# A change to a kernel

A Trainium2 kernel in raw Bass. Each change is traced through the code before it is run; then its result is given, and at the end why.

## The inputs

From the reference program:

~~~python
kernel_name = 'mk_seq_postln_d2_jaxref_r8_f1b02a'
~~~

The reference program's inputs, by name, type and shape:

~~~text
L0_attn_x: float32 [4, 1024, 128]
L0_attn_mask: int32 [4, 256]
L0_attn_Wq: float32 [128, 128]
L0_attn_bq: float32 [128]
L0_attn_Wk: float32 [128, 128]
L0_attn_bk: float32 [128]
L0_attn_Wv: float32 [128, 128]
L0_attn_bv: float32 [128]
L0_attn_Wo: float32 [128, 128]
L0_attn_bo: float32 [128]
L0_ffn_Wq: float32 [128, 2560]
L0_ffn_Wkv: float32 [128, 5120]
L0_ffn_Ws: float32 [128, 40]
L0_ffn_Wd: float32 [128, 40]
L0_ffn_Wo: float32 [64, 640]
L1_attn_Wq: float32 [128, 128]
L1_attn_bq: float32 [128]
L1_attn_Wk: float32 [128, 128]
L1_attn_bk: float32 [128]
L1_attn_Wv: float32 [128, 128]
L1_attn_bv: float32 [128]
L1_attn_Wo: float32 [128, 128]
L1_attn_bo: float32 [128]
L1_ffn_w_r: float32 [128, 1]
L1_ffn_b_r: float32 [1]
L1_ffn_W1: float32 [128, 512]
L1_ffn_b1: float32 [512]
L1_ffn_W2: float32 [512, 128]
L1_ffn_b2: float32 [128]
~~~

## The kernel

This version passes the check below. Parts that the changes do not touch are left out, as marked.

~~~python
import concourse.bass as bass
from concourse import mybir
from contextlib import ExitStack, nullcontext
F32 = mybir.dt.float32
F32R = mybir.dt.float32r
BF16 = mybir.dt.bfloat16
I32 = mybir.dt.int32
ALU = mybir.AluOpType
ACT = mybir.ActivationFunctionType
AX = mybir.AxisListType
P = 128
B, T, D = 4, 1024, 128
# ... lines 13 to 19 left out
    def __init__(self, eng, sem, base=0):
        self.eng, self.sem, self.base, self.n = eng, sem, base, 0
# ... lines 22 to 52 left out
        st.link(nc.vector.scalar_tensor_tensor(rs[:, :], half_step, 1.5, rs[:, :], ALU.add, ALU.mult))
        yield
    for half in range(2):
        for t in range(4 * half, 4 * half + 4):
            st.done(nc.vector.tensor_scalar(out[:, t, :], y[:, t, :], mv[:, t, 0:1], rs[:, t:t + 1],
                                            ALU.subtract, ALU.mult))
        yield
def layer_norm(nc, st, y, out, stats, mv, rs, tmp):
    st.settle()
    for _ in layer_norm_parts(nc, st, y, out, stats, mv, rs, tmp):
        pass
LN_PARTS = 8
LN_STEPS = 3 * NT + 3 + 9
class Signals:
    def __init__(self, nc):
        self.nc, self.held, self.handles = nc, ExitStack(), []
    def names(self, tag):
        def sem(name):
            self.handles.append(self.held.enter_context(self.nc.semaphore(tag + name)))
            return self.handles[-1]
        return sem
    def clear(self, eng):
        numbers = sorted(handle.num for handle in self.handles)
        first = 0
        for n in range(1, len(numbers) + 1):
            if n == len(numbers) or numbers[n] != numbers[n - 1] + 1:
                eng.sem_clear(range(numbers[first], numbers[n - 1] + 1))
                first = n
    def release(self):
        self.held.close()
class Programs:
    def sync(self, body):
        self.sync_body = body
    def gpsimd(self, body):
        self.gpsimd_body = body
    def scalar(self, body):
        self.scalar_body = body
    def tensor(self, body):
        self.tensor_body = body
    def vector(self, body):
        self.vector_body = body
SAFE_LOW, SAFE_HIGH = 1e-18, 1e18
def only_if(eng, flag):
    return eng.If(eng.value_load(flag[0:1, 2:3], min_val=0, max_val=1))
def safe_parts(nc, dve, judged, recips, ok, good):
    nc.vector.tensor_scalar(ok, recips, SAFE_LOW, None, ALU.is_ge).then_inc(judged, 1)
    yield
    dve.wait_ge(judged, 1)
    nc.vector.scalar_tensor_tensor(ok, recips, SAFE_HIGH, ok, ALU.is_le, ALU.mult).then_inc(judged, 1)
    yield
    dve.wait_ge(judged, 2)
    nc.vector.reduce_sum(good[:, 0:1], ok, AX.X).then_inc(judged, 1)
def turn_counts(nc, pe, judged, good, ident, row):
    pe.wait_ge(judged, 3)
    nc.tensor.matmul(row, good[:, 0:1], ident[:, :], start=True, stop=True).then_inc(judged, 1)
def raise_flag(nc, dve, judged, row, total, count, flag):
    dve.wait_ge(judged, 4)
    nc.vector.reduce_sum(total[0:1, 0:1], row, AX.X).then_inc(judged, 1)
    dve.wait_ge(judged, 5)
    nc.vector.tensor_scalar(flag, total[0:1, 0:1], float(count), None, ALU.is_lt).then_inc(judged, 1)
    dve.wait_ge(judged, 6)
class ExpertFront:
    NH, E, DH, TOP = 8, 5, 64, 3
    NG = 2 * NH
    HALF_W = 3 * DH // 2 * E
    GATE_STEPS = 2 + 4 + 2 * (E - 1) + 4 + 1 + 4
    HALVES = ((0, HALF), (HALF, T))
    def __init__(self, nc, ctx, signals, I, tag):
        NH, E, NG = self.NH, self.E, self.NG
        self.nc, self.I, self.tag = nc, I, tag
        held = lambda name, shape: ctx.enter_context(nc.sbuf_tensor(tag + name, shape, F32))
        self.picked, self.xT = held("picked", [P, 2, NT, NH * E]), held("xT", [P, T])
        self.base = self.end = nc.sbuf_base
        sb, sem = self.place, signals.names(tag)
        self.w = sb("w", [P, 2, 2, 2, self.HALF_W], F32R)
        self.raw_w = sb("raw_w", [P, 2, self.HALF_W])
        self.wg = sb("wg", [P, NG * E])
        self.xh, self.xl = sb("xh", [P, 2, T], F32R), sb("xl", [P, 2, T], F32R)
        self.gate = sb("gate", [P, NT, NG * E])
        self.g15 = sb("g15", [P, 2, NT, NH, 3, E])
# ... lines 133 to 138 stand in the diff
        size = 2 if dt == BF16 else 4
        for n in shape[1:]:
            size *= n
        self.end += -(-size // 32) * 32
        return tensor.ap()
    def load_gates(self, sp):
        at = self.NH * self.E
        sp.dma_start(self.wg[:, 0:at], self.I["L0_ffn_Ws"]).then_inc(self.w_in, 16)
        sp.dma_start(self.wg[:, at:], self.I["L0_ffn_Wd"]).then_inc(self.w_in, 16)
    def load_weights(self, sp, n, h):
# ... lines 149 to 156 stand in the diff
        self.nc.gpsimd.tensor_tensor(self.w[:, par, 1, :, :], self.raw_w[:, :, :], self.w[:, par, 0, :, :].bitcast(F32), ALU.subtract).then_inc(self.w_low, 1)
    def zero_beats(self):
        self.nc.gpsimd.memset(self.beats[:, :, :, :], 0.0).then_inc(self.clear, 1)
    def exps(self, r, bank):
        return self.nc.scalar.activation(self.gate[:, 4 * r:4 * r + 4, :], bank[:, 0:4 * self.NG * self.E].rearrange("p (t c) -> p t c", t=4), ACT.Exp, scale=-1.0)
    def split_high(self, b):
        for lo, hi in self.HALVES:
            self.nc.scalar.copy(self.xh[:, b % 2, lo:hi], self.xT[:, lo:hi]).then_inc(self.x_high, 1)
    def split_low(self, dve, b):
        for r, (lo, hi) in enumerate(self.HALVES):
            dve.wait_ge(self.x_high, 2 * b + r + 1)
            self.nc.vector.tensor_tensor(self.xl[:, b % 2, lo:hi], self.xT[:, lo:hi], self.xh[:, b % 2, lo:hi].bitcast(F32), ALU.subtract).then_inc(self.x_low, 1)
    def gate_parts(self, dve, b, shares_done=None):
        nc, gate, beats, mask, picked = self.nc, self.gate, self.beats, self.mask, self.picked
        NH, E, NG, DH = self.NH, self.E, self.NG, self.DH
        st = Steps(dve, self.steps, self.GATE_STEPS * b)
        gb = gate[:, :, :]
        st.done(nc.vector.tensor_scalar(gb, gb, 1.0, None, ALU.add))
        yield
        st.settle_apart()
        for t in range(0, NT, 2):
            st.done(nc.vector.reciprocal(gb[:, t:t + 2, :], gb[:, t:t + 2, :]))
            yield
        st.settle()
        g = gb.rearrange("p t (g e) -> p (t g) e", e=E)
        for e in range(E):
            for lo, hi, op in ((0, e, ALU.is_ge), (e + 1, E, ALU.is_gt)):
                if lo < hi:
                    st.done(nc.vector.tensor_tensor(beats[:, :, e, lo:hi], g[:, :, lo:hi], g[:, :, e:e + 1].broadcast_to([P, NT * NG, hi - lo]), op))
                    yield
        st.settle()
        for c in range(0, NT * NG, NT * NG // 4):
            some = slice(c, c + NT * NG // 4)
            st.done(nc.vector.reduce_sum(mask[:, some, :], beats[:, some, :, :], AX.X))
            yield
        st.settle()
        st.done(nc.vector.tensor_scalar(mask[:, :, :], mask[:, :, :], float(self.TOP), None, ALU.is_lt))
        yield
        st.settle()
        m = mask[:, :, :].rearrange("p (t s g) e -> p t s (g e)", t=NT, s=2)
        if shares_done is not None:
            dve.wait_ge(*shares_done)
        st.done(nc.vector.tensor_copy(picked[:, b % 2, :, :], m[:, :, 1, :]))
        yield
        by_head = lambda a: a.rearrange("p t (h e) -> p t h e", e=E)
        gs, gd = by_head(gb[:, :, 0:NH * E]), by_head(gb[:, :, NH * E:])
        laid = self.g15[:, b % 2, :, :, :, :]
        for j in (1, 2):
            st.done(nc.vector.tensor_tensor(laid[:, :, :, j, :], gs, by_head(m[:, :, 0, :]), ALU.mult))
            yield
        st.done(nc.vector.scalar_tensor_tensor(laid[:, :, :, 0, :], gd, float(DH) ** -0.5, by_head(m[:, :, 1, :]), ALU.mult, ALU.mult))
        st.settle()
        assert st.n == self.GATE_STEPS, st.n
def linear_into(nc, x_dram, out, ps, ident, I, place, signals, front):
    ctx = ExitStack()
    with ctx:
        sb = lambda name, shape, dt=F32: ctx.enter_context(nc.sbuf_tensor("a_" + name, shape, dt))
        sem = signals.names("a_")
        NJ = HD + 1
        SPENT = 4 * (4 * T + (B - 1) * NT * D)
        sb("hole", [P, (front.end - front.base - SPENT) // 4])
        relu, expo = sb("relu", [P, 2, T]), sb("expo", [P, 2, T])
        xs = sb("xs", [P, B * NT, D])
        wq, wk, wo = (sb(n, [P, D]) for n in ("wq", "wk", "wo"))
        wv = sb("wv", [P, HD, D])
        bq, bk, bv = sb("bq", [P, 1]), sb("bk", [P, 1]), sb("bv", [P, HD])
        bo_all = sb("bo_all", [P, D])
        sel, heads, spread = sb("sel", [P, HD, P]), sb("heads", [P, H]), sb("spread", [H, D])
        xT = sb("xT", [P, 2, T])
        q, k = sb("q", [P, 2, T]), sb("k", [P, 2, T])
        kv, scan, qscan = sb("kv", [P, 3, T]), sb("scan", [P, 3, T]), sb("qscan", [P, 3, T])
        den, share = sb("den", [P, NT * H]), sb("share", [P, NT * H])
        share_rows = sb("share_rows", [H, T])
        rden, vals = sb("rden", [P, T]), sb("vals", [P, T])
        xb, y = sb("xb", [P, 2, NT, D]), sb("y", [P, NT, D])
        stats, mv, rs, shift = sb("stats", [P, NT, 6]), sb("mv", [P, NT, 2]), sb("rs", [P, NT]), sb("shift", [P, NT])
        tmp = sb("tmp", [P, 2, NT])
        x_in = [sem(f"x_in{b}") for b in range(B)]
        ident_in, qk_in, sel_in, v_in, o_in, ones_rdy = map(sem, ("ident_in", "qk_in", "sel_in", "v_in", "o_in", "ones"))
        filled, used_act, used_dve = map(sem, ("filled", "used_act", "used_dve"))
# ... lines 237 to 270 left out
        def _(sp):
# ... lines 272 to 288 left out
            front.load_gates(sp)
            for n in range(2):
                front.load_weights(sp, n, n)
        @block.gpsimd
        def _(pool):
# ... lines 294 to 313 left out
            def scaled_scan(b, j):
# ... lines 315 to 318 left out
                elif s >= 3:
                    pool.wait_ge(acc_ps, b * HD + (j - 3 if j > 3 else j - 2))
                nc.gpsimd.tensor_tensor(qscan[:, s % 3, :], scan[:, s % 3, :], q[:, b % 2, :], ALU.mult).then_inc(qs_rdy, 1)
            for b in range(B):
                for j in range(NJ):
# ... lines 324 to 328 left out
                    if j == 7 and b in (1, 2):
                        front.low_weights(pool, b - 1, b - 1)
                    if j == 4 and b == B - 1:
                        pool.wait_ge(q_rdy, 2 * B)
                        front.zero_beats()
        @block.scalar
        def _(act):
            nc.scalar.preload_act_table(ACT.Exp)
            def piece(n, kind, b, half):
# ... lines 338 to 343 left out
                elif kind in ("q", "k"):
# ... lines 345 to 352 left out
                elif kind == "turn_next":
                    nc.scalar.copy(front.xT[:, cols], bank).then_inc(used_act, 1)
                elif kind == "gates":
# ... lines 356 to 358 left out
                    front.exps(half, bank).then_inc(used_act, 1)
                elif kind == "turn_share":
                    nc.scalar.copy(share_rows[:, cols], bank[0:H, :]).then_inc(used_act, 1)
                elif kind == "spread":
# ... lines 363 to 371 left out
            for b in range(B):
                for j in range(NJ):
# ... lines 374 to 376 left out
                    if j == 6 and b in (1, 2):
                        front.high_weights(act, b - 1, b - 1)
                    if j == 4 and b == B - 1:
                        act.wait_ge(*reads(index["turn_next", b, 1]))
                        front.split_high(0)
# ... lines 382 to 384 left out
        def _(pe):
            def piece(n, kind, b, half):
# ... lines 387 to 394 left out
                elif kind in ("q", "k"):
# ... lines 396 to 399 left out
                elif kind == "turn_next":
# ... lines 401 to 404 left out
                elif kind == "gates":
                    pe.wait_ge(*reads(index["turn_next", b, half]))
                    if half == 0:
                        pe.wait_ge(front.w_in, 16 * 2)
                    for j in range(4):
                        t = 4 * half + j
                        last = nc.tensor.matmul(bank[:, j * front.NG * front.E:(j + 1) * front.NG * front.E], front.xT[:, t * P:(t + 1) * P], front.wg[:, :], start=True, stop=True)
                elif kind == "den":
# ... lines 413 to 415 left out
                elif kind == "turn_share":
# ... lines 417 to 420 left out
                elif kind == "spread":
                    pe.wait_ge(*reads(index["turn_share", b, half]))
                    last = nc.tensor.matmul(bank, spread[:, :], share_rows[:, half * HALF:(half + 1) * HALF], start=True, stop=True)
                elif kind == "project":
# ... lines 425 to 465 left out
        def _(dve):
# ... lines 467 to 539 left out
            for b in range(B):
                for j in range(NJ):
# ... lines 542 to 557 left out
                    if j == 5 and b == B - 1:
                        front.split_low(dve, 0)
                        dve.wait_ge(*reads(index["gates", b, 1]))
                        dve.wait_ge(front.clear, 1)
                        gates = front.gate_parts(dve, 0)
# ... lines 563 to 579 left out
def switch_attention(nc, x, kept, ps, ident, I, place, signals, past, front, lead, recips, with_max, tag):
    NH, E, DH, TOP = 8, 5, 64, 3
    ED = E * DH
    U = 2 * NT
    HD2 = DH // 2
    HALF_W = 3 * HD2 * E
# ... lines 586 to 589 left out
    with ctx:
        sb = lambda name, shape, dt=F32: ctx.enter_context(nc.sbuf_tensor(tag + name, shape, dt))
        sem = signals.names(tag)
        out = x
        ready = front is not None
        if not ready:
            front = ExpertFront(nc, ctx, signals, I, tag)
        sb("front", [P, (front.end - front.base) // 4])
        w, wg, xh, xl, g15, picked, xT = front.w, front.wg, front.xh, front.xl, front.g15, front.picked, front.xT
        gated = sb("gated", [P, 2, 2, HALF_W])
# ... lines 600 to 619 left out
        if with_max:
            mx, neg_max = sb("mx", [P, NT]), sb("neg_max", [1, T])
            max_ps, max_rdy, neg_ps, neg_rdy = map(sem, ("max_ps", "max", "neg_ps", "neg"))
        w_in, w_low, clear, x_low, steps = front.w_in, front.w_low, front.clear, front.x_low, front.steps
        wo_in, x_kept = sem("wo_in"), sem("x_kept")
        xT_ps, xT_sb, gate_ps, gate_exp = map(sem, ("xT_ps", "xT_sb", "gate_ps", "gate_exp"))
        proj_ps, mult, tok_rdy = map(sem, ("proj_ps", "mult", "tok_rdy"))
        turn_ps, high_rdy, k_low, q_low = map(sem, ("turn_ps", "high", "k_low", "q_low"))
        swapped = [sem("swapped0"), sem("swapped1")]
        score_ps, exp_rdy, pv_done, psum_rdy = map(sem, ("score_ps", "exp", "pv", "psum_rdy"))
        sum_sb, sumT_ps = map(sem, ("sum_sb", "sumT_ps"))
        acc_sb, sum_ps, recip_rdy, accT_ps, o_rdy = map(sem, ("acc_sb", "sum_ps", "recip_rdy", "accT_ps", "o_rdy"))
        share_rdy, zT_ps, zT_sb, y_rdy = map(sem, ("share_rdy", "zT_ps", "zT_sb", "y_rdy"))
        z_rdy = [sem("z_rdy0"), sem("z_rdy1")]
        norm_steps = sem("norm_steps")
        moments, newton, normed, z_last = map(sem, ("moments", "newton", "normed", "z_last"))
        proj_b = [ps[:, 0, :], ps[:, 1, :], ps[:, 6, :], ps[:, 7, :]]
        turn_b, acc_b = ps[:, 2, :], ps[:, 3, :]
        last_b = [ps[:, 2 + k, :] for k in range(6)] + [ps[:, k, :] for k in range(4)]
        sum_b = ps[:, 1, 0:2 * P]
        score_b = [ps[:, i:i + 2, :].rearrange("p a n -> p (a n)") for i in (4, 6)]
        MULT0, TOK0, EXP0, PV0, PSUM0, SUM0 = 2, 2, 2, 4, NT - 1, 2
        ACC0 = ACCT0 = SUMT0 = O0 = SHARE0 = Z0 = ZT0 = 1
        SHARES = NT * E
        MOMENT_STEPS, NEWTON_STEPS = 2 * NT + 2, 14
        GATE_STEPS = front.GATE_STEPS
        OUT_STEPS = 10
        Z_COPIES = 8
        WAYS = len(proj_b)
        def picked_of(b, h):
            return picked[:, b % 2, :, h * E:(h + 1) * E]
        def batches(eng, body):
            for b in range(B):
                body(b, b == 0, b == B - 1)
        def run_periods(eng, period):
            def batch(b, first, last):
                for h in range(NH):
                    period(b * NH + h, b, h, h % 2,
                           before=(b - 1, NH - 1) if h == 0 else (b, h - 1),
                           ahead=(h + 2) % NH,
                           start=first and h == 0,
                           has_next=not (last and h == NH - 1),
                           projecting=not (last and h >= NH - 2),
                           splitting=not (last and h + 3 >= NH),
                           slots=slots_of(b, h, first, last),
                           norm_last=not first,
                           gates_next=not last)
            batches(eng, batch)
        def lead_pieces(n, p):
            return () if lead is None else lead.AT.get((n - (B * NH - 2), p), ())
        def last_z(half):
            return probs[:, 2 * half:2 * half + 2, :].rearrange("p a n -> p (a n)")[:, 0:3 * HALF].rearrange("p (k n) -> p k n", k=3)
        def last_y(half):
            return psum[:, half, 0:HALF]
        SLOTS = ("2A", "2B", "3A", "3B")
        def slots_of(b, h, first, last):
            if h == 0 and not last:
                return {slot: ("prepare", b + 1, k) for k, slot in enumerate(SLOTS)}
            if 1 <= h <= 3 and not first:
                return {slot: ("out", b - 1, k) for slot, k in zip(SLOTS, range(4 * (h - 1), min(4 * h, OUT_STEPS)))}
            return {}
        def copies_before(b, k):
            return Z_COPIES * b + k - k // 5
        block = ctx.enter_context(place)
        @block.sync
        def _(sp):
            if kept is not None:
                sp.dma_start(kept[:, :, :], x[:, :, :]).then_inc(x_kept, 16)
            if not ready:
                front.load_gates(sp)
                for n in range(2):
                    front.load_weights(sp, n, n)
            for e in range(E):
                at = DH * (e % 2)
                sp.dma_start(wo[at:at + DH, e // 2, :], I["L0_ffn_Wo"][:, e * D:(e + 1) * D]).then_inc(wo_in, 16)
            front.load_weights(sp, 2, 2)
            def swap_keys(n):
                sp.wait_ge(k_low, n + 1)
                for at in (0, DH):
                    other = DH - at
# ... lines 700 to 709 stand in the diff
                sp.wait_ge(proj_ps, U * B * NH)
                sp.wait_ge(tok_rdy, TOK0 + NT * B * NH)
                lead.load(sp)
                lead.lay_first(sp)
        @block.gpsimd
        def _(pool):
            if past is not None:
                past.clear(pool)
            pool.sem_inc(psum_rdy, PSUM0)
            for half in range(2):
                pool.sem_inc(z_rdy[half], Z0)
            nc.gpsimd.memset(ones[:, :], 1.0).then_inc(clear, 1)
            if not ready:
                front.zero_beats()
            def add_probs(n, par, i):
                pool.wait_ge(exp_rdy, EXP0 + NT * n + i + 1)
                if i == 1:
                    pool.wait_ge(sum_ps, SUM0 + n - 1)
                    prev = probs[:, 0, :]
                else:
                    pool.wait_ge(psum_rdy, PSUM0 + (NT - 1) * n + i - 1)
                    prev = psum[:, par, :]
                nc.gpsimd.tensor_tensor(psum[:, par, :], prev, probs[:, i % 4, :], ALU.add).then_inc(psum_rdy, 1)
            def add_share(half, n, b, h):
                pool.wait_ge(share_rdy, SHARE0 + SHARES * n + SHARES // 2 * (half + 1))
                if h == 0:
                    pool.sem_inc(z_rdy[half], 1)
                    return
                pool.wait_ge(z_rdy[half], Z0 + n)
                some = slice(half * (NT // 2), (half + 1) * (NT // 2))
                zf, sf = (a.rearrange("p t e d -> p (t e d)") for a in (z[b % 2][:, some, :, :], share[:, some, :, :]))
                nc.gpsimd.tensor_tensor(zf, zf, sf, ALU.add).then_inc(z_rdy[half], 1)
            def period(n, b, h, par, before, ahead, start, has_next, projecting, splitting, slots, norm_last, gates_next):
                for i in range(1, NT):
                    add_probs(n, par, i)
                    if i == 3 and norm_last and h == 6:
# ... lines 746 to 752 stand in the diff
            def inverse_roots(b):
                pool.wait_ge(moments, MOMENT_STEPS * (b + 1))
                st = Steps(pool, newton, NEWTON_STEPS * b)
                var, half_step = tmp[:, 0, :], tmp[:, 1, :]
                for _ in range(3):
                    st.link(nc.gpsimd.tensor_tensor(half_step, rs[:, :], rs[:, :], ALU.mult))
                    st.link(nc.gpsimd.tensor_tensor(half_step, half_step, var, ALU.mult))
                    st.link(nc.gpsimd.tensor_scalar(half_step, half_step, -0.5, 1.5, ALU.mult, ALU.add))
                    st.link(nc.gpsimd.tensor_tensor(rs[:, :], half_step, rs[:, :], ALU.mult))
                st.link(nc.gpsimd.tensor_tensor(shift[:, :], mv[:, :, 0], rs[:, :], ALU.mult))
                st.done(nc.gpsimd.tensor_scalar(shift[:, :], shift[:, :], -1.0, None, ALU.mult))
                assert st.n == NEWTON_STEPS, st.n
            for n in range(2 if ready else 0, 3):
                front.low_weights(pool, n, n % 2)
            run_periods(pool, period)
            add_share(1, B * NH - 2, B - 1, NH - 2)
            if lead is not None:
                pool.wait_ge(proj_ps, U * B * NH)
                pool.wait_ge(tok_rdy, TOK0 + NT * B * NH)
                lead.values(pool)
                pool.wait_ge(pv_done, PV0 + NT * B * NH)
        @block.scalar
        def _(act):
            nc.scalar.preload_act_table(ACT.Exp)
            act.sem_inc(exp_rdy, EXP0)
            act.sem_inc(acc_sb, ACC0)
            act.sem_inc(share_rdy, SHARE0)
            def high_weights(n, par):
                if not (isinstance(n, int) and n < 2):
                    act.wait_ge(proj_ps, U * (n - 1))
                front.high_weights(act, n, par)
            def turned_x(b, r):
                act.wait_ge(xT_ps, 2 * b + r + 1)
                if r == 0 and not (isinstance(b, int) and b == 0):
                    act.wait_ge(x_low, 2 * b)
                    act.wait_ge(normed, NT * max(b - 2, 0))
                lo, hi = HALVES[r]
                nc.scalar.copy(xT[:, lo:hi], turn_b).then_inc(xT_sb, 1)
            def gate_exps(b, r):
                act.wait_ge(gate_ps, 2 * b + r + 1)
                if not (isinstance(b, int) and b == 0):
                    act.wait_ge(steps, GATE_STEPS * b)
                front.exps(r, turn_b).then_inc(gate_exp, 1)
            def split_x(b):
                act.wait_ge(xT_sb, 2 * b + 2)
                if b >= 2:
                    act.wait_ge(proj_ps, U * NH * (b - 1))
                front.split_high(b)
            def copy_keys(n, par):
                act.wait_ge(turn_ps, 2 * n + 1)
                nc.scalar.copy(kk[:, par, 0, 0, :], turn_b).then_inc(high_rdy, 1)
            def copy_queries(n, par):
                act.wait_ge(turn_ps, 2 * n + 2)
                nc.scalar.copy(qq[:, par, 0, :], turn_b).then_inc(high_rdy, 1)
            def copy_acc(n):
                act.wait_ge(pv_done, PV0 + NT * (n + 1))
                act.wait_ge(accT_ps, ACCT0 + n)
                nc.scalar.copy(acc[:, :], acc_b).then_inc(acc_sb, 1)
            def gated_share(n, b, h, ts):
                if ts[0] == 0:
                    act.wait_ge(o_rdy, O0 + n + 1)
                    if h == 0:
                        act.wait_ge(zT_ps, ZT0 + OUT_STEPS * max(b - 1, 0))
                if ts[0] % 4 == 0:
                    act.wait_ge(z_rdy[ts[0] // 4], Z0 + n)
                for t in ts:
                    dst = z[b % 2][:, t, :, :] if h == 0 else share[:, t, :, :]
                    for e in range(E):
                        nc.scalar.activation(dst[:, e, :], o[:, t, :], ACT.Copy, scale=picked[:, b % 2, t, h * E + e:h * E + e + 1]).then_inc(share_rdy, 1)
            def copy_sums(n):
                act.wait_ge(sum_ps, SUM0 + n + 1)
                act.wait_ge(sumT_ps, SUMT0 + n)
                nc.scalar.copy(sums, sum_b).then_inc(sum_sb, 1)
            def finish_norm(b):
                if kept is not None and b == 0:
                    act.wait_ge(x_kept, 16)
                act.wait_ge(newton, NEWTON_STEPS * (b + 1))
                for t in range(NT):
                    nc.scalar.activation(out[:, b * NT + t, :], y[:, t, :], ACT.Identity, bias=shift[:, t:t + 1], scale=rs[:, t:t + 1]).then_inc(normed, 1)
            def copy_out(b, k):
                if k % 5 == 4:
                    return
                act.wait_ge(zT_ps, ZT0 + OUT_STEPS * b + k + 1)
                if k % 5 == 3:
                    nc.scalar.copy(yT, turn_b).then_inc(zT_sb, 1)
                else:
                    n_rows = min(P, ED - k % 5 * P)
                    nc.scalar.copy(zT[0:n_rows, k % 5, :], turn_b[0:n_rows, :]).then_inc(zT_sb, 1)
            def probabilities(n, i):
                act.wait_ge(score_ps, NT * n + i + 1)
                act.wait_ge(pv_done, PV0 + NT * n + i - 3)
                act.wait_ge(psum_rdy, PSUM0 + (NT - 1) * n + (max(i - 4, 1) if i >= 4 else i - 3))
                nc.scalar.activation(probs[:, i % 4, :], score_b[i % 2], ACT.Exp).then_inc(exp_rdy, 1)
            def copy_slot(slots, name):
                if name in slots:
                    kind, b, k = slots[name]
                    if kind == "out":
                        copy_out(b, k)
                    elif k < 2:
                        turned_x(b, k)
                    else:
                        gate_exps(b, k - 2)
            def period(n, b, h, par, before, ahead, start, has_next, projecting, splitting, slots, norm_last, gates_next):
                for p in range(NT // 2):
                    if p == 0 and has_next:
                        copy_keys(n + 1, 1 - par)
                    if p >= 2:
                        copy_slot(slots, f"{p}A")
                    for i in (2 * p, 2 * p + 1):
                        probabilities(n, i)
                        if p >= 2 and i % 2:
                            copy_slot(slots, f"{p}B")
                        if p >= 2 and not start:
                            gated_share(n - 1, *before, (2 * i - 8, 2 * i - 7))
                    if p == 0 and not start:
                        copy_acc(n - 1)
                        copy_sums(n - 1)
                    if p == 0 and has_next:
                        copy_queries(n + 1, 1 - par)
                    if p == 0 and h == 1 and gates_next:
# ... lines 873 to 879 stand in the diff
                act.sem_inc(gate_exp, 2)
            else:
                for r in range(2):
                    turned_x(0, r)
                for r in range(2):
                    gate_exps(0, r)
                split_x(0)
                for n in range(2):
                    high_weights(n, n)
            high_weights(2, 0)
            copy_keys(0, 0)
            copy_queries(0, 0)
            run_periods(act, period)
            last_n = B * NH - 1
            copy_acc(last_n)
            copy_sums(last_n)
            for k in range(6 if lead is None else 0):
                act.wait_ge(zT_ps, ZT0 + OUT_STEPS * (B - 1) + k + 1)
                n_rows = min(P, ED - k % 3 * P)
                nc.scalar.copy(last_z(k // 3)[0:n_rows, k % 3, :], last_b[k][0:n_rows, :]).then_inc(zT_sb, 1)
            for half in range(2 if lead is None else 0):
                act.wait_ge(zT_ps, ZT0 + OUT_STEPS * (B - 1) + 7 + half)
                nc.scalar.copy(last_y(half), last_b[6 + half]).then_inc(zT_sb, 1)
        @block.tensor
        def _(pe):
            pe.sem_inc(pv_done, PV0)
            pe.sem_inc(sum_ps, SUM0)
            pe.sem_inc(sumT_ps, SUMT0)
            pe.sem_inc(accT_ps, ACCT0)
            pe.sem_inc(zT_ps, ZT0)
            def prepare(b, k):
                r = k % 2
                if k == 2:
                    pe.wait_ge(xT_sb, 2 * b + 2)
                    pe.wait_ge(w_in, 16 * 2)
                for j in range(4):
                    t = 4 * r + j
                    if k < 2:
                        last = nc.tensor.transpose(turn_b[:, j * P:(j + 1) * P], x[:, b * NT + t, :], ident[:, :])
                    else:
                        last = nc.tensor.matmul(turn_b[:, j * NG * E:(j + 1) * NG * E], xT[:, t * P:(t + 1) * P], wg[:, :], start=True, stop=True)
                last.then_inc(xT_ps if k < 2 else gate_ps, 1)
            def prepared(b, k):
# ... lines 923 to 929 stand in the diff
                    u = 2 * t + j
                    pe.wait_ge(mult, MULT0 + max(U * n + u - WAYS + 1, 0))
                    if t == 2 and j == 1 and n >= 3:
                        pe.wait_ge(sum_sb, n - 2)
                    if u % WAYS >= 2 and n >= 2:
                        pe.wait_ge(exp_rdy, EXP0 + NT * (n - 2) + t - 1)
                    for i, (a, part) in enumerate(((xh, 0), (xl, 0), (xh, 1))):
                        last = nc.tensor.matmul(proj_b[u % WAYS][:, 0:HALF_W], a[:, x_of % 2, t * P:(t + 1) * P], w[:, par, part, j, :], start=(i == 0), stop=(i == 2))
                    last.then_inc(proj_ps, 1)
            def turn_keys(n):
                pe.wait_ge(tok_rdy, TOK0 + NT * (n + 1))
                pe.wait_ge(q_low, n)
                pe.wait_ge(o_rdy, O0 + max(n - 2, 0))
                turn(n, 1)
            def turn_queries(n):
                pe.wait_ge(k_low, n + 1)
                turn(n, 0)
            def turn(n, j):
                for p in range(NT // 2):
                    last = nc.tensor.transpose(turn_b[:, p * P:(p + 1) * P], tok[:, n % 4, j, 2 * p:2 * p + 2, :].rearrange("p a d -> p (a d)"), ident[:, :])
                last.then_inc(turn_ps, 1)
            def scores(n, par, i, has_next):
                if i == 0:
                    pe.wait_ge(q_low, n + 1)
                    pe.wait_ge(swapped[par], 32 * (n // 2 + 1))
                if i % 2 or i == 0 and with_max:
                    pe.wait_ge(mult, MULT0 + min(U * (n + 2) + 4 * (i // 2 + 1), U * B * NH))
                if i == 0:
                    if with_max:
                        query_max(n, par, has_next)
                pe.wait_ge(exp_rdy, EXP0 + NT * n + i - 1)
                for c, (k_part, q_part) in enumerate(SPLIT):
                    for side, (lo, hi) in enumerate(HALVES):
                        rows = slice(DH * side, DH * side + DH)
                        last = nc.tensor.matmul(score_b[i % 2][:, lo:hi], kk[rows, par, k_part, (side + i) % 2, i // 2 * P:(i // 2 + 1) * P], qq[rows, par, q_part, :],
                                                start=(c == 0), stop=(c == 2 and not with_max))
                if with_max:
                    for lo, hi in HALVES:
                        last = nc.tensor.matmul(score_b[i % 2][:, lo:hi], ones[0:1, :], neg_max[:, lo:hi], start=False, stop=True)
                last.then_inc(score_ps, 1)
            def query_max(n, par, has_next):
                pe.wait_ge(exp_rdy, EXP0 + NT * n)
                for qt in range(NT):
                    if qt >= 2:
                        pe.wait_ge(max_rdy, NT * n + qt - 1)
                    rows = slice(DH * (qt // 4), DH * (qt // 4) + DH)
                    for side, (lo, hi) in enumerate(HALVES):
                        for c, (k_part, q_part) in enumerate(SPLIT):
                            last = nc.tensor.matmul(score_b[qt % 2][:, lo:hi], qq[rows, par, q_part, qt % 4 * P:(qt % 4 + 1) * P], kk[rows, par, k_part, side, :],
                                                    start=(c == 0), stop=(c == 2))
                    last.then_inc(max_ps, 1)
                pe.wait_ge(max_rdy, NT * (n + 1))
                if has_next:
                    pe.wait_ge(k_low, n + 2)
                for half in range(2):
                    if half:
                        pe.wait_ge(neg_rdy, 2 * n + 1)
                    for j in range(4):
                        last = nc.tensor.matmul(turn_b[0:1, j * P:(j + 1) * P], mx[:, 4 * half + j:4 * half + j + 1], ident[:, :], start=True, stop=True)
                    last.then_inc(neg_ps, 1)
                pe.wait_ge(neg_rdy, 2 * n + 2)
            def products(n, par, i):
                pe.wait_ge(exp_rdy, EXP0 + NT * n + i + 1)
                if i == 0:
                    pe.wait_ge(acc_sb, ACC0 + n)
                for half, (lo, hi) in enumerate(HALVES):
                    last = nc.tensor.matmul(acc_b[DH * half:DH * half + DH, :], tok[:, n % 4, 2, i, :], probs[:, i % 4, lo:hi], start=(i == 0), stop=(i == NT - 1))
                last.then_inc(pv_done, 1)
            def sum_probs(n, par):
                pe.wait_ge(psum_rdy, PSUM0 + (NT - 1) * (n + 1))
                pe.wait_ge(mult, MULT0 + min(U * (n + 3) + 4, U * B * NH))
                for j in range(4):
                    last = nc.tensor.matmul(sum_b[32 * j:32 * j + 32, :], ones[:, 0:32], psum[:, par, j * 2 * P:(j + 1) * 2 * P], start=True, stop=True)
                last.then_inc(sum_ps, 1)
            def turn_sums(n):
                pe.wait_ge(sum_sb, n + 1)
                for j in range(2):
                    last = nc.tensor.transpose(turn_b[:, j * P:(j + 1) * P], sums[:, j * P:(j + 1) * P], ident[:, :])
                last.then_inc(sumT_ps, 1)
            def turn_acc(n):
# ... lines 1010 to 1014 left out
            def project_out_step(b, k):
# ... lines 1016 to 1024 left out
                elif kind == 3:
# ... lines 1026 to 1037 left out
            def slot(slots, name, n):
                if name in slots:
# ... lines 1040 to 1043 left out
                    elif kind == "prepare":
# ... lines 1045 to 1056 left out
            def period(n, b, h, par, before, ahead, start, has_next, projecting, splitting, slots, norm_last, gates_next):
                for p in range(NT // 2):
# ... lines 1059 to 1084 left out
                    for k in lead_pieces(n, p):
                        if k == 0:
                            pe.wait_ge(mult, MULT0 + U * B * NH)
# ... lines 1088 to 1113 left out
            pe.wait_ge(mult, MULT0 + U * B * NH)
# ... lines 1115 to 1137 left out
        def _(dve):
# ... lines 1139 to 1141 left out
            def gate_parts(b):
                dve.wait_ge(gate_exp, 2 * b + 2)
                return front.gate_parts(dve, b, (share_rdy, SHARE0 + SHARES * NH * (b - 1)) if b >= 2 else None)
            def gate_part(n, b, h, t, j):
# ... lines 1146 to 1148 left out
                dve.wait_ge(proj_ps, U * n + u + 1)
                g = g15[:, b % 2, t, h, :, :]
                shape = lambda a: a.rearrange("p (j d e) -> p j d e", j=3, e=E)
                nc.vector.tensor_tensor(shape(gated[:, t % 2, j, :]), shape(proj_b[u % WAYS][:, 0:HALF_W]),
# ... lines 1153 to 1159 left out
            def sum_experts(n, t):
                dve.wait_ge(mult, MULT0 + U * n + 2 * t + 2)
# ... lines 1162 to 1229 left out
            def period(n, b, h, par, before, ahead, start, has_next, projecting, splitting, slots, norm_last, gates_next):
# ... lines 1231 to 1234 left out
                for p in range(NT // 2):
# ... lines 1236 to 1256 left out
                    if gates_next and h == 1 and p == 2:
                        front.split_low(dve, b + 1)
# ... lines 1259 to 1271 left out
            if not ready:
                front.split_low(dve, 0)
# ... lines 1274 to 1293 left out
def rotary_attention(nc, x, out, ps, ident, I, place, signals, tag):
# ... lines 1295 to 1307 left out
    with ctx:
        sb = lambda name, shape, dt=F32: ctx.enter_context(nc.sbuf_tensor(tag + name, shape, dt))
        sem = signals.names(tag)
# ... lines 1311 to 1346 left out
        heads_dram = nc.dram_tensor(tag + "heads", [B, 2, H, 4, HD, T], F32).ap()
# ... lines 1348 to 1445 left out
        def _(pe):
# ... lines 1447 to 1457 left out
            def piece(index, kind, half, b):
# ... lines 1459 to 1473 left out
                for j in range(4):
# ... lines 1475 to 1477 left out
                    elif kind == "turn_out":
                        last = nc.tensor.transpose(cols, ao[:, t, :], ident[:, :])
                    elif kind == "v":
                        last = nc.tensor.matmul(cols, xT[:, t * P:(t + 1) * P], wv[:, :], start=True, stop=True)
                    elif kind == "project_out":
# ... lines 1483 to 1543 left out
            def batch(b, first, last):
                at = pieces(b, first, last)
                for i in range(BS):
# ... lines 1547 to 1549 left out
                    elif not first:
# ... lines 1551 to 1561 left out
        def _(dve):
# ... lines 1563 to 1571 left out
            def piece(index, kind, half, b):
# ... lines 1573 to 1578 left out
                elif kind == "turn_out":
                    nc.vector.tensor_copy(aoT[:, cols], bank).then_inc(used, 1)
                elif kind == "v":
                    nc.vector.tensor_tensor(v[:, bass.ds(b * NT + 4 * half, 4), :], tiles, b_all[:, 0, :].unsqueeze(1).broadcast_to([P, 4, D]), ALU.add).then_inc(used, 1)
                elif kind == "project_out":
# ... lines 1584 to 1586 left out
                elif kind in ("q", "k"):
# ... lines 1588 to 1687 left out
class RotaryLead:
# ... lines 1689 to 1694 left out
    def __init__(self, nc, signals, x, ps, ident, I, tag):
# ... lines 1696 to 1698 left out
        sem, sb = signals.names(tag), self.place
# ... lines 1700 to 1716 left out
        self.heads = nc.dram_tensor(tag + "heads", [B, 2, H, 4, HD, T], F32).ap()
# ... lines 1718 to 1749 left out
    def lay_out(self, sp, b, groups, laid, js=(0, 1)):
# ... lines 1751 to 1758 left out
        G, par = self.G, g % 2
# ... lines 1760 to 1783 left out
    def take(self, dve, k):
# ... lines 1785 to 1790 left out
        elif kind == "v":
# ... lines 1792 to 1794 left out
        elif kind in ("q", "k"):
# ... lines 1796 to 1816 left out
def rotary_led(nc, x, ps, ident, place, signals, lead, tail, ahead, recips, flag, tag):
# ... lines 1818 to 1831 left out
    with ctx:
        sb = lead.place
        sem = signals.names(tag)
# ... lines 1835 to 1924 left out
        def _(pe):
            pe.sem_inc(score_ps, ONE + SC)
            pe.sem_inc(pv_done, ONE + STEPS)
            def piece(index, kind, half, b, turned=0):
# ... lines 1929 to 1941 left out
                for j in range(4):
# ... lines 1943 to 1945 left out
                    elif kind == "turn_out":
                        last = nc.tensor.transpose(cols, ao[:, t, :], ident[:, :])
                    elif kind == "v":
                        last = nc.tensor.matmul(cols, xT[:, t * P:(t + 1) * P], wv[:, :], start=True, stop=True)
                    elif kind == "project_out":
# ... lines 1951 to 2016 left out
        def _(dve):
# ... lines 2018 to 2020 left out
            def piece(index, kind, half, b):
# ... lines 2022 to 2027 left out
                elif kind == "turn_x":
                    nc.vector.tensor_copy(xT[:, cols], bank).then_inc(used, 1)
                elif kind == "turn_out":
                    nc.vector.tensor_copy(aoT[:, cols], bank).then_inc(used, 1)
                elif kind == "v":
                    nc.vector.tensor_tensor(v[:, bass.ds(b * NT + 4 * half, 4), :], tiles, b_all[:, 0, :].unsqueeze(1).broadcast_to([P, 4, D]), ALU.add).then_inc(used, 1)
                elif kind == "project_out":
# ... lines 2035 to 2037 left out
                elif kind in ("q", "k"):
# ... lines 2039 to 2121 left out
        sem = signals.names(tag)
# ... lines 2123 to 2387 left out
    sem = signals.names("redo_")
# ... lines 2389 to 2468 left out
def program(nc, I, out_dram):
    ctx = ExitStack()
    with ctx:
# ... lines 2472 to 2475 left out
        kept = nc.dram_tensor("r1_kept", [P, B * NT, D], F32).ap()
        linear, middle, depth = (Signals(nc) for _ in range(3))
        with ExitStack() as held:
            recips = held.enter_context(nc.sbuf_tensor("recips", [P, RotaryLead.COUNTS + B * H * NT], F32))
            front = ExpertFront(nc, held, middle, I, "b_")
            linear_into(nc, I["L0_attn_x"], r1, ps, ident, I, nc.Block(), linear, front)
            expert, rotary, ending = Programs(), Programs(), Programs()
            lead = RotaryLead(nc, middle, r1, ps, ident, I, "c_")
            tail = switch_attention(nc, r1, kept, ps, ident, I, nullcontext(expert), middle, linear, front, lead, recips[:, 0:lead.COUNTS], False, "b_")
# ... lines 2485 to 2547 left out
def kernel(**inputs):
# ... lines 2549 to 2563 left out
    for name, value in given.items():
        a = _np.ascontiguousarray(value)
        arrays[f"in_{name}"] = a
        aps[name] = nc.dram_tensor(f"in_{name}", a.shape, _mybir.dt.from_np(a.dtype), kind="ExternalInput").ap()
    out = nc.dram_tensor("out", (B, T, D), F32, kind="ExternalOutput").ap()
# ... lines 2569 to 2571 left out
~~~

## The check

Each version is built for the chip and then run in the instruction-level simulator with its race detector on. The run must end, and the outputs must be finite and agree with the reference within bounds. A version can fail by a data race, a semaphore race, a deadlock, NaN or inf, wrong values, a read of memory that it has not written, or a refusal by the build. The simulator fills memory that was never written with NaN and refuses most reads of bytes that still belong to an earlier tile.

## Change 1, to the kernel above

~~~diff
--- before.py
+++ after.py
@@ -133,6 +133,8 @@
         self.beats = sb("beats", [P, NT * NG, E, E], BF16)
         self.mask = sb("mask", [P, NT * NG, E])
         self.w_in, self.raw_in, self.w_high, self.w_low = map(sem, ("w_in", "raw_in", "w_high", "w_low"))
+        self.w_kept, self.w_back = ([sem(f"{name}{par}") for par in range(2)] for name in ("w_kept", "w_back"))
+        self.split_w = nc.dram_tensor(tag + "split_w", [NH, P, 2, 2, self.HALF_W], F32).ap()
         self.clear, self.x_high, self.x_low, self.steps = map(sem, ("clear", "x_high", "x_low", "steps"))
     def place(self, name, shape, dt=F32):
         tensor = self.nc.alloc_sbuf_tensor_at(self.tag + name, shape, dt, offset=self.end)
@@ -149,8 +151,23 @@
         if n:
             sp.wait_ge(self.w_low, n)
         sp.dma_start(self.raw_w[:, :, :], self.I["L0_ffn_W"][h]).then_inc(self.raw_in, 16)
+    def keep_weights(self, sp, n):
+        sp.wait_ge(self.w_low, n + 1)
+        sp.dma_start(self.split_w[n], self.w[:, n % 2, :, :, :].bitcast(F32)).then_inc(self.w_kept[n % 2], 16)
+    def reload_weights(self, sp, n):
+        if n == self.NH:
+            for par in range(2):
+                sp.wait_ge(self.w_kept[par], 16 * self.NH // 2)
+        sp.dma_start(self.w[:, n % 2, :, :, :].bitcast(F32), self.split_w[n % self.NH]).then_inc(self.w_back[n % 2], 16)
+    def weights_ready(self, pe, n):
+        if n < self.NH:
+            pe.wait_ge(self.w_low, n + 1)
+        else:
+            pe.wait_ge(self.w_back[n % 2], 16 * ((n - self.NH) // 2 + 1))
     def high_weights(self, act, n, par):
         act.wait_ge(self.raw_in, 16 * (n + 1))
+        if n >= 2:
+            act.wait_ge(self.w_kept[par], 16 * (n // 2))
         self.nc.scalar.copy(self.w[:, par, 0, :, :], self.raw_w[:, :, :]).then_inc(self.w_high, 1)
     def low_weights(self, pool, n, par):
         pool.wait_ge(self.w_high, n + 1)
@@ -700,10 +717,18 @@
                     sp.dma_start(kk[at:at + DH, n % 2, :, 1, :].bitcast(F32), kk[other:other + DH, n % 2, :, 0, :].bitcast(F32)).then_inc(swapped[n % 2], 16)
             def batch(b, first, last):
                 for h in range(NH):
-                    if not (last and h + 3 >= NH):
-                        front.load_weights(sp, b * NH + h + 3, (h + 3) % NH)
+                    n = b * NH + h
+                    if n + 3 < NH:
+                        front.load_weights(sp, n + 3, n + 3)
+                    elif n + 3 < B * NH:
+                        sp.wait_ge(proj_ps, U * (n + 2))
+                        front.reload_weights(sp, n + 3)
+                    if n + 2 < NH:
+                        front.keep_weights(sp, n + 2)
                     if not (last and h == NH - 1):
                         swap_keys(b * NH + h + 1)
+            for n in range(2):
+                front.keep_weights(sp, n)
             swap_keys(0)
             batches(sp, batch)
             if lead is not None:
@@ -746,7 +771,7 @@
                         inverse_roots(b - 1)
                     if i == 1 and n >= 2:
                         add_share(1, n - 2, *((b, h - 2) if h >= 2 else (b - 1, NH - 2 + h)))
-                    if i == 5 and splitting:
+                    if i == 5 and n + 3 < NH:
                         front.low_weights(pool, n + 3, 1 - par)
                     if i == 7 and not start:
                         add_share(0, n - 1, *before)
@@ -873,7 +898,7 @@
                         split_x(b + 1)
                     if p == 1 and h == 7 and norm_last:
                         finish_norm(b - 1)
-                    if p == 1 and splitting:
+                    if p == 1 and n + 3 < NH:
                         high_weights(n + 3, 1 - par)
             if ready:
                 act.sem_inc(xT_sb, 2)
@@ -923,7 +948,7 @@
                 pe.wait_ge(xT_sb if k < 2 else gate_exp, 2 * b + k % 2 + 1)
             def project(n, par, t, x_of, new_x):
                 if t == 0:
-                    pe.wait_ge(w_low, n + 1)
+                    front.weights_ready(pe, n)
                 if t % 4 == 0 and new_x:
                     pe.wait_ge(x_low, 2 * x_of + t // 4 + 1)
                 for j in range(2):
~~~

### Trace

1. Hunks in order.
- `__init__`: new semaphores `w_kept[0..1]` and `w_back[0..1]`; new DRAM tensor `split_w`, shape [8, 128, 2, 2, 480], F32 (`HALF_W` = 96·5 = 480).
- `keep_weights` copies `w[:, n % 2]` to `split_w[n]`. `reload_weights` copies it back. `weights_ready` picks PE's wait. `high_weights` gains a wait on `w_kept[par]`.
- Sync `batch`: raw loads only while n+3 < 8, reloads after that, keeps for n+2 < 8; keeps 0 and 1 come before `swap_keys(0)`.
- Pool: `low_weights` only while n+3 < 8.
- ACT: `high_weights` only while n+3 < 8.
- PE `project`: `weights_ready` replaces the `w_low` wait.

2. Values of the index. `batches` is `for b in range(B)`, so n is a Python int and the new `if` tests resolve at build time. U = 16, NH = 8, B·NH = 32. `16 * self.NH // 2` parses as (16·8)//2 = 64.

3. Who splits which head. `linear_into` splits heads 0 and 1 (`front.high_weights(act, b - 1, b - 1)` for b in 1, 2); there n < 2, so the new wait is skipped. `switch_attention` splits head 2 before the periods, and heads 3..7 in periods 0..4. So `w_high` and `w_low` end at 8 and `raw_in` at 128. Raw loads: 0, 1, 2, then 3..7 at h = 0..4, each behind `sp.wait_ge(self.w_low, n)`. The removed blocks carried waits on `w_high`, `raw_in`, `w_low` and `proj_ps`. The first three served only `raw_w` and the split. The last protected `w` from overwrite, and step 6 follows it.

4. Keeps. Keep n waits `w_low >= n + 1`. Pool increments `w_low` at the subtract that writes part 1, itself behind `w_high >= n + 1` for part 0, so both parts of `w[:, n % 2]` are written. Keeps run for 0, 1 (prologue) and 2..7 (batch n = 0..5). Even heads raise `w_kept[0]` four times, to 64; odd heads do the same to `w_kept[1]`. All eight `split_w` slices are written before any read, subject to step 6.

Can ACT overwrite `w[:, par, 0]` while keep n−2 still reads it? `act.wait_ge(self.w_kept[par], 16 * (n // 2))` gives 16 for n = 2 (keep 0), 16 for n = 3 (keep 1), 32 for n = 4 (keeps 0, 2), 48 for n = 7 (keeps 1, 3, 5). In the periods par is `1 - par` = (n+3) % 2, the parity of the head being split. Pool's write of part 1 follows `w_high`, so it also lands after keep n−2.

5. Two DMAs in flight on one semaphore? The Trainium skill, "DMA: Bandwidth & Descriptors", warns that a later DMA's early engine completions can fill the count of an earlier one. Keep n issues after `w_low >= n + 1`, which follows high n, which waited for `w_kept[par]` at the full count of keep n−2. One keep per parity is in flight. Keeps 6 and 7 are read only by the wait for 64, the sum of all four. For `w_back`, reload m issues after `proj_ps >= U·(m−1)`, meaning project m−2 finished, and that project waited for the full count of reload m−2. Each wait has a single set of increments that can meet it.

6. Reloads, m = n+3 from 8 to 31. At n = 5, `sp.wait_ge(proj_ps, U * (n + 2))` is 112 = projects 0..6 complete; project 6 is the last PE reader of `w[:, 0]`. This is the `U * (n - 1)` of ACT's removed wait with n = 8. The increment sits on the last matmul of each u, and matmuls complete in program order.

Another reader of `w[:, 0]` is keep 6, issued at n = 4; the wait for 64 on `w_kept[0]` covers it, and covers the write of `split_w[0]`. Reload 9 at n = 6 waits `proj_ps >= 128` and overwrites `w[:, 1]`; keep 7 must be complete. The m = 8 branch waits on both parities, on the same sequencer, earlier.

7. That second wait needs a closer look. At n = 5 the code order on the sync engine is:
- `n + 3 < NH`: 8 < 8 is false; `elif` branch taken.
- `sp.wait_ge(proj_ps, 112)`.
- `reload_weights(sp, 8)`: `sp.wait_ge(self.w_kept[0], 64)`, then `sp.wait_ge(self.w_kept[1], 64)`.
- only afterwards `if n + 2 < NH`: 7 < 8, `front.keep_weights(sp, 7)`.

Which increments of `w_kept[1]` are issued before the wait? Keep 1 (prologue), keep 3 (n = 1), keep 5 (n = 3): 48. Keep 7, the fourth, stands after the wait in the same instruction stream. Only `keep_weights` increments `w_kept`, and every call to it in the diff is on `sp`. The same skill page states that a semaphore wait happens on the issuing sequencer before dispatch, so the DMA behind it is not issued. `w_kept[1]` stays at 48, and the wait for 64 never passes. This corrects step 6: the cover it gave to keep 7 is a wait on an instruction not yet issued.

8. Is anything met earlier? Prologue: keeps 0 and 1 need `w_low >= 2`, reached in `linear_into`. High 2 needs keep 0 and load 2, both issued ahead of `swap_keys(0)`. At n = 0: load 3 and keep 2 need `w_low >= 3`, from Pool's prologue. At n = 1: load 4 and keep 3 need `w_low >= 4`, the same value, so keep adds no later wait than the load beside it. At n = 4: load 7 and keep 6 need `w_low >= 7`. High 7 needs `w_kept[1] >= 48`, available. Project 6 needs `w_low >= 7`, so 112 is reachable; the PE call sites are left out, and a stall there would be a hang as well.

9. Legality. Both new DMAs use `.bitcast(F32)` on the F32R tile against an F32 DRAM tensor, so no cast is asked of the sync queue. Shapes agree at [128, 2, 2, 480], contiguous 7680 bytes per partition, partitions on dim 0. No SBUF is added. Semaphores grow by four per `ExpertFront`; the total cannot be formed from the printed lines. A second front takes a different `tag`, which keeps `split_w` names apart.

10. PE counts. `weights_ready` for n = 8 waits `w_back[0] >= 16`, n = 9 `w_back[1] >= 16`, n = 31 `w_back[1] >= 192`, twelve odd reloads 9..31. The counts agree, but reload 8 never issues, so project 8 stalls, and `swap_keys(6)` is never reached either.

11. Weighing. The accesses of the keeps to `w` and `split_w` before n = 5 are ordered by the waits in steps 4 and 5. The wait in step 7 blocks on every schedule, at batch 0, h = 5. A refusal over the semaphore count is possible but unsupported by the printed lines. The run should stop with the sync engine waiting for `w_kept[1] >= 64` at 48: a deadlock.

Verdict before the run: it deadlocks (chance of passing: 2 in 100).

### Result

The version deadlocked.

~~~text
DeadlockException: Deadlock detected!
simulate(): machine quiescent with 8 timeline(s) still parked — deadlock:
  Core 0: SP waits for an instruction of its own.
  The program has branches, so an instruction said to be still to come may never run.
  Core 0: SP is stuck at I-1603 (DMACopy, kernel.py:161): b_w_kept1 (Sem105) is 48 and must be >= 64. SP I-1605 (DMACopy, kernel.py:156) would add 16, but comes 1 instruction after this wait, on the same engine.
  Core 0: DVE is stuck at I-17863 (TensorTensor, kernel.py:1177): b_proj_ps (Sem156) is 128 and must be >= 129. PE I-8558 (Matmult, kernel.py:962) would add 1, but comes 3 instructions after I-8555, where PE is stuck; 383 more instructions would add to it.
  Core 0: PL is stuck at I-2040 (EventSemaphore, just before kernel.py:757): b_exp (Sem166) is 50 and must be >= 52. ACT I-3555 (Activation, kernel.py:870) would add 1, but comes 2 instructions after I-3551, where ACT is stuck; 207 more instructions would add to it.
  Core 0: ACT is stuck at I-3551 (TensorCopy, kernel.py:828): b_turn_ps (Sem159) is 14 and must be >= 15. PE I-8579 (Matmult, kernel.py:974) would add 1, but comes 19 instructions after I-8555, where PE is stuck; 49 more instructions would add to it.
  Core 0: PE is stuck at I-8555 (EventSemaphore, just before kernel.py:962): b_w_back0 (Sem106) is 0 and must be >= 16. SP I-1603 (DMACopy, kernel.py:161) would add 16, but SP is stuck at it; 11 more instructions would add to it.
~~~

## Trying a fix

Step 7 found this: SP I-1603 holds `b_w_kept1` at 48, needing 64, while keep 7 (I-1605) follows it; PE waits on `b_w_back0`. Keep 7 must precede reload 8. Swapping the blocks adds no later wait: `w_low >= 8` is reached in period 4.

~~~diff
--- before.py
+++ after.py
@@ -719,4 +719,6 @@
                 for h in range(NH):
                     n = b * NH + h
+                    if n + 2 < NH:
+                        front.keep_weights(sp, n + 2)
                     if n + 3 < NH:
                         front.load_weights(sp, n + 3, n + 3)
@@ -724,6 +726,4 @@
                         sp.wait_ge(proj_ps, U * (n + 2))
                         front.reload_weights(sp, n + 3)
-                    if n + 2 < NH:
-                        front.keep_weights(sp, n + 2)
                     if not (last and h == NH - 1):
                         swap_keys(b * NH + h + 1)
~~~

Keep 7 now raises `w_kept[1]` to 64 before reload 8 waits for it. For earlier heads, keep n+2 and load n+3 both need `w_low >= n + 3`, so their swap adds no cycle. The reloads have never run: a missing order that the removed ACT and Pool waits supplied to left-out code could now show as a race. The printed waits cover `w` and `split_w`, so a pass is likely. Chance of passing: 84 in 100.

The patched version passed the check.

The patched version passed in the simulator and was not run on a chip. The patch cures the fault: the wait for 64 stands, and keep 7 is now issued ahead of it. Loads 3 to 7 now stand behind a keep. "Keep 7 must precede reload 8" holds only because `reload_weights` waits on both parities; waiting for each parity at its own first reload would let the old order through as well (not run), since keep 7 would then stand ahead of reload 9. The race that the forecast feared did not show.

## Why change 1 failed

An engine cannot pass a wait whose missing increment stands later in its own stream; the message names it: "SP waits for an instruction of its own". Before the change, raw load n waited on `w_low >= n`, which Pool reaches from the loads before n, so no load waited on a later DMA of the sync engine. A chip would hang too (not run): the Trainium skill, "DMA: Bandwidth & Descriptors", has the issuing sequencer wait before it dispatches a DMA.

The trace in hindsight. Step 7 decided it, and it withdrew the cover that step 6 had credited to keep 7. In step 3, "each behind `sp.wait_ge(self.w_low, n)`" holds for loads 1 to 7; `if n:` skips that wait for load 0, without effect here. Step 8 rested on PE call sites that are left out; the message settles that doubt, since `b_proj_ps` stands at 128, past the 112 needed. Step 9 left the semaphore total open; the version was built and simulated, so the four new semaphores per front fit. Step 10's stall of project 8 is the one reported at I-8555. The patched version passed, so no second fault was hidden behind the first in this check.

To carry over. When a change adds a wait on a semaphore that the waiting engine's own instructions or DMAs also increment, run the loop trip that holds the wait in code order. Of that engine's increments, count only those issued above the wait; an increment from another engine counts if it does not itself depend on something behind the wait. A boundary trip, where the last producer and the first consumer share an iteration, is worth running by hand.
